# A change to a kernel

A Trainium2 kernel in raw Bass. Each change is traced through the code before it is run; then its result is given, and at the end why.

## The inputs

From the reference program:

~~~python
kernel_name = 'mk_adj_resnorm_d2_adj_r2_282e44'
~~~

The reference program's inputs, by name, type and shape:

~~~text
x: float32 [8, 1024, 128]
adj: float32 [1024, 1024]
L0_gnn_W1: float32 [128, 256]
L0_gnn_W2: float32 [256, 512]
L0_gnn_W3: float32 [512, 128]
L1_gnn_Wg0: float32 [128, 128]
L1_gnn_bg0: float32 [128]
L1_gnn_Wg1: float32 [128, 128]
L1_gnn_bg1: float32 [128]
L1_gnn_Wih: float32 [4, 512, 128]
L1_gnn_Whh: float32 [4, 512, 128]
L1_gnn_bih: float32 [4, 512]
L1_gnn_bhh: float32 [4, 512]
~~~

## The kernel

This version passes the check below. Parts that the changes do not touch are left out, as marked.

~~~python
from collections import namedtuple
from contextlib import ExitStack
import numpy as np
import concourse.bass as bass
import concourse.mybir as mybir
F32 = mybir.dt.float32
F32R = mybir.dt.float32r
I32 = mybir.dt.int32
ALU = mybir.AluOpType
ACT = mybir.ActivationFunctionType
P = 128
BANK = 512
BANKS = 8
HI, LO = 0, 1
# ... lines 15 to 25 left out
def build(nc, x, adj_t, w1, w2, w3, wg0, bg0, wg1, bg1, wih_t, whh_t, bih, bhh, out):
    B, N, F = x.shape
    H1, H2 = w1.shape[1], w2.shape[1]
    MT = N // P
    HALVES = N // BANK
    K2, K3 = H1 // P, H2 // P
    PAIRS = B // 2
    G4 = SKIPS * P
    assert F == P and HALVES == 2 and w3.shape[1] == F and wih_t.shape == (SKIPS, F, 4 * F)
    ctx = ExitStack()
    with ctx:
# ... lines 37 to 42 left out
        def sb(name, shape, dt, at=None):
            size = 4 * int(np.prod(shape[1:]))
            return nc.alloc_sbuf_tensor_at(name, shape, dt, offset=place(size) if at is None else at)
        KB = 1024
        adj_at = place(2 * MT * N * 4)
        adj = sb("adj", [P, 2, MT, N], F32R, adj_at)
        square = sb("square", [P, MT, N], F32, adj_at + MT * N * 4)
        xb_at = place(4 * B * N)
        xb = sb("xb", [P, B, MT, F], F32, xb_at)
        node = sb("node", [P, 2, N], F32R)
        big_at = place(32 * KB)
        y1 = sb("y1", [P, 2, N], F32R, big_at)
        h1 = sb("h1", [P, 2, MT, H1], F32R, big_at + 8 * KB)
        h2 = sb("h2", [P, 2, K3, N], F32R, big_at)
        adj_raw = sb("adj_raw", [P, MT, N], F32, big_at)
        lw = sb("lw", [P, 2, 2 * SKIPS - 1, G4], F32R, big_at)
        rowsum = sb("rowsum", [P, N], F32R, big_at + 28 * KB)
# ... lines 60 to 65 stand in the diff
        hs_at = r2_at + 8 * KB
        h0 = sb("h0", [P, 2, N], F32R, hs_at)
        r3_at = place(16 * KB)
        s3 = sb("s3", [P, 2, MT, 2, F], F32R, r3_at)
        w0_at = place(4 * 2 * (H1 + K2 * H2 + K3 * F))
        w1s = sb("w1s", [P, 2, H1], F32R, w0_at)
        w2s = sb("w2s", [P, 2, K2, H2], F32R, w0_at + 8 * H1)
        w3s = sb("w3s", [P, K3, 2, F], F32R, w0_at + 8 * (H1 + K2 * H2))
        lw_raw_at = place(4 * (2 * SKIPS - 1) * G4 + 64)
        lw_raw = sb("lw_raw", [P, 2 * SKIPS - 1, G4], F32, lw_raw_at)
        WIDE, NARROW = BANK + 2, 4 * RUN
        lstm_end = [r3_at]
        def lstm(name, shape, dt):
            at = lstm_end[0]
            lstm_end[0] += (4 * int(np.prod(shape[1:])) + 63) // 64 * 64
            return sb(name, shape, dt, at)
        ht = lstm("ht", [P, 2, N], F32R)
# ... lines 83 to 86 left out
        hstep = lstm("hstep", [P, 2, BANK], F32R)
        hstep_x = lstm("hstep_x", [P, 2, NARROW], F32R)
        assert lstm_end[0] <= lw_raw_at + 4 * (2 * SKIPS - 1) * G4 + 64
        lstm_end[0] = adj_at
        ht_last = lstm("ht_last", [P, 2, N], F32R)
# ... lines 92 to 95 left out
        hstep_last = lstm("hstep_last", [P, 2, BANK], F32R)
        assert lstm_end[0] <= adj_at + 2 * MT * N * 4
        hw_late = sb("hw_late", [P, 2, RUNS * PITCH], F32R, xb_at)
        OUT_BEFORE_LATE = 4
        assert 4 * 2 * RUNS * PITCH <= 3 * 4 * N
        wg_raw_at = place(2 * KB)
        wg_raw = sb("wg_raw", [P, 4, F], F32, wg_raw_at)
        wgs = sb("wgs", [P, 2, 2, F], F32R)
        cross_at = place(2 * KB)
        bparts = sb("bparts", [P, 2, 2, F], F32R, cross_at)
        bias0 = [sb("bias0_a", [P, BANK], F32, cross_at), sb("bias0_b", [P, BANK], F32, wg_raw_at)]
        brow = sb("brow", [P, 2, F], F32R)
        ident_f = sb("ident_f", [P, P], F32)
        ones = sb("ones", [P, P], F32R)
        lb_raw = sb("lb_raw", [P, 2, SKIPS * 4], F32)
        lb = sb("lb", [P, SKIPS * 4], F32)
        sel = sb("sel", [P, 4], F32)
        stats = sb("stats", [P, 16, 6], F32)
        mv = sb("mv", [P, 16, 2], F32)
        took_wait = sb("took_wait", [P, 2], F32)
        newton = sb("newton", [P, 3, 16], F32)
        assert top[0] <= nc.sbuf_usable_end
# ... lines 118 to 124 stand in the diff
        w0_in = sem("w0_in")
        lw_in = sem("lw_in")
        eye_set = sem("eye_set")
        const_set = sem("const_set")
        own = sem("own")
        ln_step = sem("ln_step")
        cell_step = sem("cell_step")
        sq_done = sem("sq_done")
        sq_act = sem("sq_act")
        adj_used = sem("adj_used")
        a_mm, a_hi, a_lo = sem("a_mm"), sem("a_hi"), sem("a_lo")
        a_ln = sem("a_ln")
        b_mm, b_hi, b_lo = sem("b_mm"), sem("b_hi"), sem("b_lo")
        acc_step = sem("acc_step")
        acc_hi, acc_lo = sem("acc_hi"), sem("acc_lo")
        sum_mm, sum_hi, sum_lo = sem("sum_mm"), sem("sum_hi"), sem("sum_lo")
        bias_mm, bias_set = sem("bias_mm"), sem("bias_set")
        bias_add = sem("bias_add")
        lw_hi, lw_lo = sem("lw_hi"), sem("lw_lo")
        gate_mm = sem("gate_mm")
        gate_act = sem("gate_act")
        cell_done = sem("cell_done")
        tanh_done = sem("tanh_done")
        h_done = sem("h_done")
        runs_set = sem("runs_set")
        fin_mm = sem("fin_mm")
        fin_add = sem("fin_add")
        shift_set = sem("shift_set")
        out_ready = sem("out_ready")
        half_ready = sem("half_ready")
        out_done = sem("out_done")
        A1, P1, A2, P2, P3, A3 = HALVES, MT * H1 // BANK, HALVES * K2, HALVES * K3, 2 * HALVES, MT // 2
        A_MM = A1 + P1 + A2 + P2 + P3
        A_LO = A_MM + 1
# ... lines 159 to 166 stand in the diff
        assert K3 == 4 and len(TAIL_UNITS) == P2 + P3
        def tail_unit(j, *unit):
            return j * A_MM + A1 + P1 + A2 + TAIL_UNITS.index(unit)
        assert A_MM_PAIR % BANKS == 0
        def a_lo_of(q):
            if q < 0:
                return a_lo_of(q + A_MM_PAIR) - A_LO_PAIR
            if q >= 2 * A_MM:
# ... lines 175 to 180 stand in the diff
        B_MM = 8
        GB = 6
        def splits(slot):
            return slot < B - 1
        def b_lo_of(slot, r):
            return r + 1 + (r >= 6 and splits(slot))
        Step = namedtuple("Step", "stream p s w0 n back held")
        WINDOWS = {1: BANK, 2: N // 2, 3: 4 * RUN, 4: 3 * RUN}
        X, Y, Z = 0, 1, 2
        def step(stream, p, s, w0=0, back=None, held=False):
            return Step(stream, p, s, w0, WINDOWS[p], (2 if stream == X else 1) if back is None else back, held)
        def finished_by(item, begun):
# ... lines 193 to 196 left out
        SLOT = [step(Y, 1, 0), ("stats", 3), ("adj_x", 0, 0, 8), ("ahead",), step(X, 3, 0),
                ("adj_x", 1, 0, 8), step(X, 3, 1), ("wg0", 0), ("wg0", 1), ("ahead",), step(X, 3, 2),
                ("adj_h", 0, 0, 4), ("adj_h", 0, 4, 8), ("ahead",), step(X, 4, 0), ("ahead",),
                step(Y, 1, 0, BANK), ("ahead",), step(X, 4, 1), ("ahead",), ("adj_h", 1, 0, 6),
# ... lines 201 to 203 left out
        DRAIN = [("adj_x", 0, 0, 4), step(Y, 1, 0, held=True), step(X, 3, 0), ("adj_x", 0, 4, 8),
                ("ahead",), ("adj_x", 1, 0, 4), step(Y, 1, 0, BANK), ("adj_x", 1, 4, 8),
# ... lines 206 to 209 left out
        LAST = [step(Z, 1, 0), step(Y, 3, 1, back=2, held=True), step(Z, 1, 0, BANK),
# ... lines 211 to 305 left out
        def span(u):
            return slice(0, u.n)
        def h_in(slot, back):
            return ht_last if slot - back == B - 1 else ht
        def runs_in(slot, back):
            return hw_last if slot - back == B - 1 else hw_late if slot - back == B - 2 else hw
        def full_in(slot, back):
            return hfull_last if slot - back == B - 1 else hfull_late if slot - back == B - 2 else hfull
# ... lines 314 to 327 left out
        def spread(of, first, rows):
            return bass.AP(tensor=of, offset=first, ap=[[int(np.prod(of.shape[1:])), P], *rows,
                                                        [1, PER_BLOCK], [PER_BLOCK, RUN]])
        def half_of_runs(part, odd):
            return part.rearrange("q (a b s v) -> q s b a v", a=PER_BLOCK, s=2, v=PITCH)[:, odd, :, :, 0:RUN]
        def loop_slot_steps_match():
            for slot in (LOOP0, LOOP0 + 1):
                for k in range(len(steps_of(slot))):
                    assert needs(slot, k) == needs(slot + 2, k)
        loop_slot_steps_match()
        def whh(p):
            return SKIPS + p - 2
        def f32(ap):
            return ap.bitcast(F32)
# ... lines 342 to 358 stand in the diff
            sp.dma_start(lb_raw[:, 0, :], bih).then_inc(lw_in, 16)
            sp.dma_start(lb_raw[:, 1, :], bhh).then_inc(lw_in, 16)
            sp.dma_start(lw_raw[:, 0:SKIPS, :], wih_t.rearrange("s f g -> f s g")).then_inc(lw_in, 16)
            sp.dma_start(lw_raw[:, SKIPS:, :], whh_t[1:].rearrange("s f g -> f s g")).then_inc(lw_in, 16)
            sp.wait_ge(a_mm, PAIRS * A_MM_PAIR - A3)
            for m in range(MT):
                sp.dma_start(adj_raw[:, m, :], adj_t[m * P:(m + 1) * P, :]).then_inc(adj_in[m], 16)
            with sp.Fori(0, B - 1) as b:
                sp.wait_ge(out_ready, b + 1)
                sp.dma_start(out[bass.ds(b, 1)].rearrange("b (t p) c -> p (b t) c", p=P),
                             xb[:, bass.ds(b, 1)].rearrange("p b t c -> p (b t) c")
                             ).then_inc(out_done, 16)
            for v, done in ((0, (out_ready, B)), (1, (half_ready, 1))):
                sp.wait_ge(*done)
                sp.dma_start(out[B - 1].rearrange("(t p) c -> p t c", p=P)[:, 4 * v:4 * v + 4, :],
                             xb[:, B - 1, 4 * v:4 * v + 4, :]).then_inc(out_done, 16)
            sp.wait_ge(out_done, 16 * (B + 1))
        @block.gpsimd
        def _(pool):
            nc.gpsimd.memset(ident_f[:], 1.0).then_inc(eye_set, 1)
            pool.wait_ge(eye_set, 1)
            nc.gpsimd.affine_select(out=ident_f[:], in_=ident_f[:], compare_op=ALU.is_equal, fill=0.0,
                                    base=0, pattern=[[-1, P]], channel_multiplier=1).then_inc(eye_set, 1)
            back = 1
            for slot in range(back, SLOTS):
                steps = steps_of(slot)
                ready = max(k for k, u in enumerate(steps) if u.p == 1 and u.back == back)
                if slot - back < B - 2:
                    ready = max([ready] + [k for k, u in enumerate(steps) if (u.p, u.s) == (4, 2)])
                if slot - back == B - 2:
                    pool.wait_ge(out_done, 16 * OUT_BEFORE_LATE)
                pool.wait_ge(h_done, AHEAD["unit"][slot] + ready + 1)
                of, to = h_in(slot, back), runs_in(slot, back)
                for i in (HI, LO):
                    last = nc.gpsimd.tensor_copy(half_of_runs(to[:, i, :], 0), f32(spread(of, i * N, [[N // 2, 2]])))
                last.then_inc(runs_set, 1)
        @block.tensor
        def _(pe):
            def product(dst, stat, mov, start, stop):
                pe.matmul(dst, stat(HI), mov(HI), start=start, stop=False)
                pe.matmul(dst, stat(HI), mov(LO), start=False, stop=False)
                return pe.matmul(dst, stat(LO), mov(HI), start=False, stop=stop)
            def adj_by(dst, src, half, m0=0, m1=MT, tile_ready=None):
                for m in range(m0, m1):
                    if tile_ready is not None:
                        tile_ready(m)
                    last = product(dst, lambda i: src(i, m),
                                   lambda i: adj[:, i, m, half * BANK:(half + 1) * BANK], m == 0, m == MT - 1)
# ... lines 407 to 441 stand in the diff
                            bank_free(q)
                            def x_tile(i, m):
                                return node[:, i, m * P:(m + 1) * P]
                            m0 = 0
                            if (j, half) == (1, 0):
                                m0 = MT // 2
                                adj_by(ps[:, q % BANKS, :], x_tile, half, 0, m0)
                                turn_half(0, 1)
                            adj_by(ps[:, q % BANKS, :], x_tile, half, m0).then_inc(a_mm, 1)
# ... lines 451 to 463 stand in the diff
                    for half in range(HALVES):
# ... lines 465 to 471 stand in the diff
                    y2_unit = h1_unit + P1
                    for what, half, g in TAIL_UNITS:
# ... lines 474 to 480 stand in the diff
                            last.then_inc(a_mm, 1)
# ... lines 482 to 488 stand in the diff
                        elif half == 0:
                            turn_half(j, half)
                        q += 1
# ... lines 492 to 498 stand in the diff
                        for t in range(2):
                            nt = (2 * u + t) * P
                            dst = ps[:, (q + u) % BANKS, 2 * t * F:(2 * t + 2) * F]
                            for a, b in ((HI, HI), (HI, LO), (LO, HI)):
                                last = pe.matmul(dst, adj[:, a, m, nt:nt + P],
                                                 s3[:, b, m, :, :].rearrange("p j c -> p (j c)"),
                                                 start=(m == 0 and t == 0 and (a, b) == (HI, HI)),
                                                 stop=(m == MT - 1 and a == LO), skip_group_check=True)
                        if m == MT - 1:
                            last.then_inc(a_mm, 1)
# ... lines 509 to 514 stand in the diff
            def bias_product(dst, stat, mov, start):
                return pe.matmul(dst, stat, mov, start=start, stop=True)
            def pe_slot(slot, turn):
                waited = [-1]
                def lo_reached(n):
                    if n > waited[0]:
                        waited[0] = n
                        pe.wait_ge(b_lo, ahead("lo", slot, turn, B_PRE + n))
                def bank_free(r):
                    if r >= 2:
                        lo_reached(b_lo_of(slot, r - 2))
                    elif slot == 0 and r == 1:
                        pe.wait_ge(a_lo, A_PRE + PAIRS * A_LO_PAIR)
                    elif slot >= 3:
                        pe.wait_ge(fin_add, ahead("fin", slot, turn, r - 1))
                def mm_unit(r):
                    return ps[:, GB + r % 2, :]
                if slot == 0:
                    pe.wait_ge(a_lo, A_PRE + PAIRS * A_LO_PAIR - 1)
                if 0 < slot < B:
                    lo_reached(0)
                k, gate, n_fin, begun = 0, 0, 0, False
                for item in items(slot):
                    if isinstance(item, Step) or item[0] == "ahead":
# ... lines 539 to 541 left out
                        if u.p == 1:
                            lo_reached(0)
                        names = gates_of(u.s)
                        reads = needs(slot, k)
                        def gate_bank(a):
                            return ps[:, (AHEAD["gate"][slot] + gate + a) % GB, 0:u.n]
# ... lines 548 to 574 left out
                    elif item[0] == "adj_x":
                        _, half, m0, m1 = item
# ... lines 577 to 584 left out
                    elif item[0] == "wg0":
# ... lines 586 to 588 left out
                        for t in range(4):
                            nt = (4 * v + t) * P
                            dst = mm_unit(2 + v)[:, t * F:(t + 1) * F]
# ... lines 592 to 594 left out
                    elif item[0] == "rowsum":
                        pe.wait_ge(acc_lo, 1)
                        pe.wait_ge(const_set, 1)
                        for half in range(HALVES):
                            cols = slice(half * BANK, (half + 1) * BANK)
# ... lines 600 to 611 left out
                    elif item[0] == "adj_h":
                        _, half, m0, m1 = item
                        if m0 == 0:
                            bank_free(4 + half)
                        def h_tile_ready(m):
                            lo_reached(b_lo_of(slot, 2 + m // 4))
                        last = adj_by(mm_unit(4 + half), lambda i, m: node[:, i, m * P:(m + 1) * P], half,
# ... lines 619 to 621 left out
                    elif item[0] == "wg1":
                        half = item[1]
                        bank_free(6 + half)
                        lo_reached(b_lo_of(slot, 4 + half))
                        cols = slice(half * BANK, (half + 1) * BANK)
                        product(mm_unit(half), lambda i: wgs[:, i, 1, :], lambda i: z[:, i, cols],
                                True, False)
                        bias_product(mm_unit(half), brow[:, 1, :], rowsum[:, cols], False).then_inc(b_mm, 1)
                    elif item[0] == "fin":
                        _, v, back = item
# ... lines 632 to 635 left out
                        if slot < B:
                            lo_reached(b_lo_of(slot, 6 + v))
                        else:
                            lo_reached(0)
                            pe.wait_ge(fin_add, ahead("fin", slot, turn, n_fin - 1))
                        for t in range(4):
                            at = (2 * v + t // 2) * OPEN_BLOCK + t % 2 * P
                            last = pe.transpose(mm_unit(v)[:, t * F:(t + 1) * F], full_in(slot, back)[:, at:at + P],
                                                ident_f[:])
                        last.then_inc(fin_mm, 1)
                        n_fin += 1
            slots(pe, pe_slot)
        @block.scalar
        def _(act):
            def x_hi(batch, done):
# ... lines 651 to 685 stand in the diff
                    for half in range(HALVES):
# ... lines 687 to 694 stand in the diff
                            hi_part(h2[:, HI, g, cols], ACT.Relu)
                        elif what == TURNED:
                            act.wait_ge(a_mm, mm0 + (q + 1))
                            nc.scalar.activation(
# ... lines 699 to 704 stand in the diff
                    act.wait_ge(adj_used, (PAIRS - 1) * (MT - 1) + (m + 1))
                else:
                    act.wait_ge(a_mm, PAIRS * A_MM_PAIR)
                nc.scalar.activation(adj[:, HI, m, :], adj_raw[:, m, :], ACT.Copy).then_inc(b_hi, 1)
            act.wait_ge(acc_step, ADDED - 1)
            nc.scalar.activation(h0[:, HI, :], tile_sum[:], ACT.Copy).then_inc(acc_hi, 1)
            def act_slot(slot, turn):
                def hi_part(r, dst, func):
                    act.wait_ge(b_mm, ahead("mm", slot, turn, r + 1))
                    nc.scalar.activation(dst, ps[:, GB + r % 2, :], func).then_inc(b_hi, 1)
                k, gate, begun, n_ended = 0, 0, [], 0
                for item in items(slot):
                    if isinstance(item, Step):
# ... lines 718 to 720 left out
                        if back is not None:
                            act.wait_ge(h_done, ahead("unit", slot, turn, k - back + 1))
                        for g in gates_of(u.s):
                            act.wait_ge(gate_mm, ahead("gate", slot, turn, gate + 1))
                            col = (u.p - 1) * 4 + g
                            nc.scalar.activation(gates_in(u.stream)[:, g, at],
                                                 ps[:, (AHEAD["gate"][slot] + gate) % GB, 0:u.n],
# ... lines 728 to 737 left out
                    if item[0] == "weights":
                        act.wait_ge(lw_in, 16 * 8)
                        act.wait_ge(b_lo, MT)
                        for i in range(LW):
                            nc.scalar.activation(lw[:, HI, i, :], lw_raw[:, i, :], ACT.Copy).then_inc(lw_hi, 1)
                    cols = None if len(item) == 1 else slice(item[1] * BANK, (item[1] + 1) * BANK)
                    if item[0] == "adj_x" and item[3] == MT:
                        hi_part(item[1], z[:, HI, cols], ACT.Copy)
                    elif item[0] == "rowsum":
                        act.wait_ge(sum_mm, 1)
                        nc.scalar.activation(h0[:, HI, :], ps[:, 0:2, :].rearrange("p a c -> p (a c)"),
                                             ACT.Copy).then_inc(sum_hi, 1)
                    elif item[0] == "bias":
                        act.wait_ge(bias_mm, 1)
                        for v in range(2):
                            nc.scalar.activation(bias0[v][:], ps[:, v, :], ACT.Copy).then_inc(bias_set, 1)
                    elif item[0] == "wg0":
                        act.wait_ge(bias_add, ahead("bias", slot, turn, item[1] + 1))
                        nc.scalar.activation(node[:, HI, cols], ps[:, GB + item[1], :], ACT.Relu).then_inc(b_hi, 1)
# ... lines 757 to 769 left out
        def _(dve):
            def lo_part(dst, src, hi, done):
                nc.vector.tensor_tensor(dst, src, f32(hi), ALU.subtract).then_inc(done, 1)
# ... lines 773 to 777 left out
            def x_lo(batch, done):
                src = xb[:, batch:batch + 1] if isinstance(batch, int) else xb[:, bass.ds(batch, 1)]
                lo_part(node[:, LO, :], src.rearrange("p b t c -> p (b t c)"), node[:, HI, :], done)
# ... lines 781 to 785 left out
            def group_stats(groups, at, rows_last=None):
# ... lines 787 to 789 left out
                for g, _ in groups:
# ... lines 791 to 804 left out
                for i in range(NEWTON):
                    dve.wait_ge(ln_step, at + (5 + 3 * i))
                    nc.vector.scalar_tensor_tensor(out=t, in0=y, scalar=-0.5, in1=v, op0=ALU.mult,
                                                   op1=ALU.mult).then_inc(ln_step, 1)
                    dve.wait_ge(ln_step, at + (5 + 3 * i + 1))
                    nc.vector.tensor_tensor(t, t, y, ALU.mult).then_inc(ln_step, 1)
                    dve.wait_ge(ln_step, at + (5 + 3 * i + 2))
                    nc.vector.scalar_tensor_tensor(out=y, in0=t, scalar=1.5, in1=y, op0=ALU.add,
                                                   op1=ALU.mult).then_inc(ln_step, 1)
            def scale_rows(groups, at, done):
                dve.wait_ge(ln_step, at + LN_STEPS)
                for g, rows in groups:
# ... lines 817 to 838 stand in the diff
                    w3s[:, :, HI, :], a_lo)
            def pair(it, first=False):
                if not first:
# ... lines 842 to 861 stand in the diff
                                h1[:, HI, 2 * u:2 * u + 2, :].rearrange("p t g -> p (t g)"), a_lo)
                        q, n_hi = q + 1, n_hi + 1
                    if j == 0 and not first:
                        scale_rows(pair_rows(it - 1), (it - 1) * LN_STEPS, a_ln)
                    for half in range(HALVES):
                        for k in range(K2):
                            hi_ready()
# ... lines 869 to 884 stand in the diff
                            hi_ready()
                            hi = s3[:, HI, 4 * half:4 * half + 4, j, :]
                            lo_part(s3[:, LO, 4 * half:4 * half + 4, j, :], bank().rearrange("p (t c) -> p t c", t=4),
                                    hi, a_lo)
                        q, n_hi = q + 1, n_hi + 1
            def pair_sums(it):
                for u in range(A3):
                    q = 2 * A_MM + u
                    dve.wait_ge(a_mm, it * A_MM_PAIR + (q + 1))
                    rows = xb[:, pick(it * 2, 2), 2 * u:2 * u + 2, :]
                    nc.vector.tensor_tensor(rows, rows, ps[:, q % BANKS, :].rearrange(
                        "p (t j c) -> p j t c", t=2, j=2), ALU.add).then_inc(a_lo, 1)
            def pair_rows(it):
                return [(MT * j + t, xb[:, pick(it * 2 + j, 1), t, :].rearrange("p b c -> p (b c)"))
                        for j in range(2) for t in range(MT)]
            def pair_stats(it):
                dve.wait_ge(a_lo, it * A_LO_PAIR + (A_PRE + A_LO_PAIR))
                group_stats(pair_rows(it), it * LN_STEPS)
            pair(0, first=True)
# ... lines 904 to 912 left out
            nc.vector.tensor_tensor(wgs[:, LO, :, :], wg_raw[:, 0:2, :], f32(wgs[:, HI, :, :]), ALU.subtract)
            nc.vector.tensor_tensor(bparts[:, LO, :, :], wg_raw[:, 2:4, :], f32(bparts[:, HI, :, :]),
# ... lines 915 to 918 left out
            nc.vector.scalar_tensor_tensor(out=brow[:].rearrange("p a c -> p (a c)"),
                                           in0=f32(bparts[:, LO, :, :]).rearrange("p a c -> p (a c)"),
# ... lines 921 to 926 left out
            for m in range(MT):
                for n in range(1 if m == 0 else m + 2, min(m + 3, ADDED)):
                    dve.wait_ge(adj_in[n], 32)
# ... lines 930 to 940 left out
            def dve_slot(slot, turn):
                def hi_ready(n):
                    dve.wait_ge(b_hi, ahead("lo", slot, turn, B_PRE + n))
# ... lines 944 to 948 left out
                for item in items(slot):
                    if isinstance(item, Step):
# ... lines 951 to 966 left out
                        for v in finished_by(u, begun):
# ... lines 968 to 979 left out
                            if v.s < v.p - 1:
                                to = hstep_in(v.stream)[:, :, span(v)]
                                hi, lo = to[:, HI], to[:, LO]
                            elif v.p == 1:
# ... lines 984 to 986 left out
                                hi, lo = to[:, HI], to[:, LO]
                            elif v.p == 2:
                                hi, lo = (half_of_runs(runs_in(slot, v.back)[:, i, :], 1) for i in (HI, LO))
                                h = spread(gates_in(v.stream), GO * WIDE, [[N // BLOCKS, 2]])
                            else:
                                hi, lo = (runs_in(slot, v.back)[:, i, :].rearrange(
                                    "q (w s v) -> q s w v", s=3, v=PITCH)[:, 2, :, 0:RUN] for i in (HI, LO))
                                h = h.rearrange("q (w v) -> q w v", v=RUN)
                            nc.vector.tensor_copy(hi, h).then_inc(cell_step, 1)
# ... lines 996 to 998 left out
                            if (v.p, v.s) == (3, 2):
                                dve.wait_ge(h_done, ahead("unit", slot, turn, n_ended))
                                hi, lo = (f32(runs_in(slot, v.back)[:, i, :]).rearrange(
# ... lines 1002 to 1015 left out
                    cols = None if len(item) == 1 else slice(item[1] * BANK, (item[1] + 1) * BANK)
# ... lines 1017 to 1046 left out
                    elif item[0] == "fin":
                        _, v, back = item
# ... lines 1049 to 1051 left out
                        nc.vector.tensor_tensor(rows, rows, ps[:, GB + v, :], ALU.add).then_inc(fin_add, 1)
# ... lines 1053 to 1106 left out
~~~

## The check

Each version is built for the chip and then run in the instruction-level simulator with its race detector on. The run must end, and the outputs must be finite and agree with the reference within bounds. A version can fail by a data race, a semaphore race, a deadlock, NaN or inf, wrong values, a read of memory that it has not written, or a refusal by the build. The simulator fills memory that was never written with NaN and refuses most reads of bytes that still belong to an earlier tile.

## Change 1, to the kernel above

~~~diff
--- before.py
+++ after.py
@@ -60,6 +60,8 @@
         r2_at = place(16 * KB)
         y2 = sb("y2", [P, 2, K2, N], F32R, r2_at)
         s3t = sb("s3t", [P, N], F32, r2_at)
+        node_b = sb("node_b", [P, 2, N], F32R, r2_at + 8 * KB)
+        assert 4 * (H1 + K2 * H2 + K3 * F) <= 8 * KB
         w0_raw = sb("w0_raw", [P, H1 + K2 * H2 + K3 * F], F32, r2_at)
         tile_sum = sb("tile_sum", [P, N], F32, r2_at + 4 * N)
         z = sb("z", [P, 2, N], F32R, r2_at)
@@ -118,7 +120,9 @@
         ps = ctx.enter_context(nc.psum_tensor("ps", [P, BANKS, BANK], F32))
         def sem(name):
             return ctx.enter_context(nc.semaphore(name))
-        x0_in = sem("x0_in")
+        x_first_in = [sem("x0_first_in"), sem("x1_first_in")]
+        x_rest_in = [sem("x0_rest_in"), sem("x1_rest_in")]
+        adj0_left_in = sem("adj0_left_in")
         xr_in = sem("xr_in")
         adj_in = [sem(f"adj_in{m}") for m in range(MT)]
         w1_in = sem("w1_in")
@@ -159,8 +163,13 @@
         A_MM_PAIR, A_LO_PAIR = 2 * A_MM + A3, 2 * A_LO + A3
         A_HI = A_LO - HALVES
         A_HI_PAIR = 2 * A_HI
-        A_PRE = 1 + MT + 2
-        W1_AT = 5
+        PRE = ["adj0 left", "x0 first", "adj0 right", "x1 first", "adj1", "x0 rest", "adj2", "x1 rest", "adj3", "adj4",
+               "w1", "adj5", "adj6", "adj7", "w2 w3"]
+        X_FIRST = 2
+        ACT_SQUARES = (1, 2, 4, 6)
+        A_PRE = len(PRE) - 1
+        def prepared(name):
+            return PRE.index(name) + 1
         H2_UNIT, S3_UNIT, TURNED = 0, 1, 2
         TAIL_UNITS = ([(H2_UNIT, 0, g) for g in range(K3)] + [(H2_UNIT, 1, 0), (H2_UNIT, 1, 1), (S3_UNIT, 0, 0), (H2_UNIT, 1, 2), (H2_UNIT, 1, 3),
                       (TURNED, 0, 0), (S3_UNIT, 1, 0), (TURNED, 1, 0)])
@@ -175,6 +184,12 @@
                 return 2 * A_LO + (q - 2 * A_MM) + 1
             j, r = divmod(q, A_MM)
             return j * A_LO + r + 1 + (r >= A1 + P1 + A2)
+        def a_lo_of_first(q):
+            if q < 0:
+                return 0
+            if q >= A_MM + A1:
+                return a_lo_of(q)
+            return q - A_MM + A1 + 2 if q >= A_MM else q + 2 + (A1 if q >= A1 else 0)
         LW = 2 * SKIPS - 1
         B_PRE = MT
         ADDED = 7
@@ -342,17 +357,23 @@
         block = ctx.enter_context(nc.Block())
         @block.sync
         def _(sp):
-            for m in range(MT):
-                if m == 1:
-                    sp.dma_start(xb[:, 0], x[0].rearrange("(t p) c -> p t c", p=P)).then_inc(x0_in, 16)
-                if m == W1_AT:
+            def load_x(j, tiles, landed):
+                sp.dma_start(xb[:, j, tiles], x[j].rearrange("(t p) c -> p t c", p=P)[:, tiles]).then_inc(landed, 16)
+            for half, landed in ((0, adj0_left_in), (1, adj_in[0])):
+                cols = slice(half * BANK, (half + 1) * BANK)
+                sp.dma_start(square[:, 0, cols], adj_t[0:P, cols]).then_inc(landed, 16)
+                load_x(half, slice(0, X_FIRST), x_first_in[half])
+            for m in range(1, MT):
+                sp.dma_start(square[:, m, :], adj_t[m * P:(m + 1) * P, :]).then_inc(adj_in[m], 16)
+                if m in (1, 3):
+                    load_x(m // 2, slice(X_FIRST, MT), x_rest_in[m // 2])
+                if m == 4:
                     sp.dma_start(w0_raw[:, 0:H1], w1).then_inc(w1_in, 16)
-                sp.dma_start(square[:, m, :], adj_t[m * P:(m + 1) * P, :]).then_inc(adj_in[m], 16)
             sp.dma_start(w0_raw[:, H1:H1 + K2 * H2].rearrange("p (k g) -> p k g", k=K2),
                          w2.rearrange("(k p) g -> p k g", p=P)).then_inc(w0_in, 16)
             sp.dma_start(w0_raw[:, H1 + K2 * H2:].rearrange("p (k g) -> p k g", k=K3),
                          w3.rearrange("(k p) g -> p k g", p=P)).then_inc(w0_in, 16)
-            for b in range(1, B):
+            for b in range(2, B):
                 sp.dma_start(xb[:, b], x[b].rearrange("(t p) c -> p t c", p=P)).then_inc(xr_in, 16)
             for k, small in enumerate((wg0, wg1, bg0, bg1)):
                 sp.dma_start(wg_raw[:, k, :], small).then_inc(lw_in, 16)
@@ -407,35 +428,47 @@
                 return last
             def pair_products(it, first=False):
                 waited = [-A_PRE]
+                lo_of = a_lo_of_first if first else a_lo_of
                 def lo_reached(n):
                     if n > waited[0]:
                         waited[0] = n
                         pe.wait_ge(a_lo, it * A_LO_PAIR + (A_PRE + n))
                 def bank_free(q):
-                    lo_reached(a_lo_of(q - BANKS))
+                    if first and q < A_MM and q % BANKS in (A_MM % BANKS, A_MM % BANKS + 1):
+                        lo_reached(lo_of(A_MM + q % BANKS - A_MM % BANKS))
+                    elif first and A_MM <= q - BANKS < A_MM + A1:
+                        lo_reached(lo_of(q - 2 * BANKS))
+                    else:
+                        lo_reached(lo_of(q - BANKS))
                 def turn_half(j, half):
                     q = tail_unit(j, TURNED, half, 0)
                     bank_free(q)
-                    lo_reached(a_lo_of(tail_unit(j, S3_UNIT, half, 0)))
+                    lo_reached(lo_of(tail_unit(j, S3_UNIT, half, 0)))
                     for t in range(4):
                         nt = (4 * half + t) * P
                         last = pe.transpose(ps[:, q % BANKS, t * F:(t + 1) * F], s3t[:, nt:nt + P], ident_f[:])
                     last.then_inc(a_mm, 1)
                 for j in range(2):
                     q = j * A_MM
-                    if j == 1:
+                    if j == 1 and not first:
                         lo_reached(a_lo_of(A1 + P1 + A2 - 1) + 1)
-                    elif first:
-                        lo_reached(1 - A_PRE)
-                    if first and j == 0:
-                        for m in range(MT):
-                            lo_reached(1 + (m + 1) + (m >= W1_AT) - A_PRE)
+                    if first:
+                        def prepared_by_now(name):
+                            lo_reached(prepared(name) - A_PRE)
+                        def both_halves(of, q0, m):
                             for half in range(HALVES):
-                                last = product(ps[:, half, :], lambda i: node[:, i, m * P:(m + 1) * P],
+                                if m == 0:
+                                    prepared_by_now(("adj0 left", "adj0 right")[half])
+                                last = product(ps[:, (q0 + half) % BANKS, :], lambda i: of[:, i, m * P:(m + 1) * P],
                                                lambda i: adj[:, i, m, half * BANK:(half + 1) * BANK],
                                                m == 0, m == MT - 1)
                                 if m == MT - 1:
                                     last.then_inc(a_mm, 1)
+                        for m in range(MT) if j == 0 else ():
+                            prepared_by_now("x0 first" if m == 0 else f"adj{m}")
+                            both_halves(node, 0, m)
+                            prepared_by_now("x1 first" if m < X_FIRST else "x1 rest")
+                            both_halves(node_b, A_MM, m)
                         q += HALVES
                     else:
                         for half in range(HALVES):
@@ -451,13 +484,16 @@
                             q += 1
                     lo_reached(0)
                     per = BANK // H1
+                    y_in = node if first and j == 1 else y1
                     for u in range(P1):
                         bank_free(q)
-                        lo_reached(a_lo_of(j * A_MM + u * per * P // BANK))
+                        lo_reached(lo_of(j * A_MM + u * per * P // BANK))
                         for t in range(per):
                             nt = (u * per + t) * P
+                            if first and (j, u, t) == (1, 0, per - 1):
+                                turn_half(0, 1)
                             last = product(ps[:, q % BANKS, t * H1:(t + 1) * H1],
-                                           lambda i: y1[:, i, nt:nt + P], lambda i: w1s[:, i, :], True, True)
+                                           lambda i: y_in[:, i, nt:nt + P], lambda i: w1s[:, i, :], True, True)
                         last.then_inc(a_mm, 1)
                         q += 1
                     h1_unit = j * A_MM + A1
@@ -465,7 +501,7 @@
                         for k in range(K2):
                             bank_free(q)
                             def h1_ready(m):
-                                lo_reached(a_lo_of(h1_unit + m // per))
+                                lo_reached(lo_of(h1_unit + m // per))
                             adj_by(ps[:, q % BANKS, :], lambda i, m: h1[:, i, m, k * P:(k + 1) * P], half,
                                    tile_ready=h1_ready if half == 0 and k == 0 else None).then_inc(a_mm, 1)
                             q += 1
@@ -474,7 +510,7 @@
                         cols = slice(half * BANK, (half + 1) * BANK)
                         if what == H2_UNIT:
                             bank_free(q)
-                            lo_reached(a_lo_of(y2_unit + (half + 1) * K2 - 1))
+                            lo_reached(lo_of(y2_unit + (half + 1) * K2 - 1))
                             for k in range(K2):
                                 last = product(ps[:, q % BANKS, :], lambda i: w2s[:, i, k, g * P:(g + 1) * P],
                                                lambda i: y2[:, i, k, cols], k == 0, k == K2 - 1)
@@ -482,7 +518,7 @@
                         elif what == S3_UNIT:
                             bank_free(q)
                             for k in range(K3):
-                                lo_reached(a_lo_of(tail_unit(j, H2_UNIT, half, k)))
+                                lo_reached(lo_of(tail_unit(j, H2_UNIT, half, k)))
                                 last = product(ps[:, q % BANKS, :], lambda i: w3s[:, k, i, :],
                                                lambda i: h2[:, i, k, cols], k == 0, k == K3 - 1)
                             last.then_inc(a_mm, 1)
@@ -492,7 +528,7 @@
                 for m in range(MT):
                     if m == 1:
                         turn_half(1, 1)
-                    lo_reached(a_lo_of(tail_unit(1, TURNED, m // 4, 0)))
+                    lo_reached(lo_of(tail_unit(1, TURNED, m // 4, 0)))
                     for u in range(A3):
                         if m == 0:
                             bank_free(q + u)
@@ -509,6 +545,8 @@
                     if m < MT - 1:
                         last.then_inc(adj_used, 1)
             pe.wait_ge(eye_set, 2)
+            for _ in range(18):
+                pe.transpose(ps[:, BANKS - 3, 0:P], ident_f[:], ident_f[:])
             pair_products(0, first=True)
             with pe.Fori(1, PAIRS) as it:
                 pair_products(it)
@@ -651,35 +689,56 @@
                 src = xb[:, batch:batch + 1] if isinstance(batch, int) else xb[:, bass.ds(batch, 1)]
                 nc.scalar.activation(node[:, HI, :], src.rearrange("p b t c -> p (b t c)"),
                                      ACT.Copy).then_inc(done, 1)
-            act.wait_ge(x0_in, 16)
-            nc.scalar.activation(node[:, HI, :], xb[:, 0].rearrange("p t c -> p (t c)"),
-                                 ACT.Copy).then_inc(a_hi, 1)
-            for m in range(MT):
-                if m == W1_AT:
+            def adj_hi(m, cols, squared):
+                if squared is None:
+                    nc.scalar.activation(square[:, m, cols], square[:, m, cols], ACT.Square).then_inc(sq_act, 1)
+                    act.wait_ge(sq_act, m // 2 + 2 if m > 1 else m + 1)
+                else:
+                    act.wait_ge(sq_done, squared)
+                nc.scalar.activation(adj[:, HI, m, cols], square[:, m, cols], ACT.Copy).then_inc(a_hi, 1)
+            def x_part_hi(dst, src):
+                nc.scalar.activation(dst, src.rearrange("p t c -> p (t c)"), ACT.Copy).then_inc(a_hi, 1)
+            first, rest = slice(0, X_FIRST), slice(X_FIRST, MT)
+            adj_hi(0, slice(0, BANK), 1)
+            act.wait_ge(x_first_in[0], 16)
+            x_part_hi(node[:, HI, 0:X_FIRST * P], xb[:, 0, first])
+            act.wait_ge(adj_in[0], 16)
+            adj_hi(0, slice(BANK, N), None)
+            act.wait_ge(x_first_in[1], 16)
+            x_part_hi(node_b[:, HI, 0:X_FIRST * P], xb[:, 1, first])
+            for m in range(1, MT):
+                if m in ACT_SQUARES:
+                    act.wait_ge(adj_in[m], 16)
+                adj_hi(m, slice(0, N), None if m in ACT_SQUARES else (m + 1) // 2)
+                if m in (1, 2):
+                    act.wait_ge(x_rest_in[m - 1], 16)
+                    x_part_hi((node, node_b)[m - 1][:, HI, X_FIRST * P:], xb[:, m - 1, rest])
+                if m == 4:
                     act.wait_ge(w1_in, 16)
                     nc.scalar.activation(w1s[:, HI, :], w0_raw[:, 0:H1], ACT.Copy).then_inc(a_hi, 1)
-                if m % 2:
-                    act.wait_ge(adj_in[m], 16)
-                    nc.scalar.activation(square[:, m, :], square[:, m, :], ACT.Square).then_inc(sq_act, 1)
-                    act.wait_ge(sq_act, m // 2 + 1)
-                else:
-                    act.wait_ge(sq_done, m // 2 + 1)
-                nc.scalar.activation(adj[:, HI, m, :], square[:, m, :], ACT.Copy).then_inc(a_hi, 1)
             act.wait_ge(w0_in, 32)
             nc.scalar.activation(w2s[:, HI, :, :].rearrange("p k g -> p (k g)"), w0_raw[:, H1:H1 + K2 * H2],
                                  ACT.Copy)
             nc.scalar.activation(w3s[:, :, HI, :], w0_raw[:, H1 + K2 * H2:].rearrange("p (k g) -> p k g", k=K3),
                                  ACT.Copy).then_inc(a_hi, 1)
-            with act.Fori(0, PAIRS) as it:
+            def pair(it, first=False):
                 for j in range(2):
                     mm0 = it * A_MM_PAIR + j * A_MM
                     q = 0
+                    after_a1 = mm0 + (A1 if first and j == 0 else 0)
                     def hi_part(dst, func):
                         act.wait_ge(a_mm, mm0 + (q + 1))
                         nc.scalar.activation(dst, ps[:, (j * A_MM + q) % BANKS, :], func).then_inc(a_hi, 1)
-                    for half in range(HALVES):
+                    for half in range(HALVES) if not first or j == 0 else ():
                         hi_part(y1[:, HI, half * BANK:(half + 1) * BANK], ACT.Copy)
                         q += 1
+                    if first and j == 0:
+                        for half in range(HALVES):
+                            act.wait_ge(a_mm, A1 + half + 1)
+                            nc.scalar.activation(node[:, HI, half * BANK:(half + 1) * BANK],
+                                                 ps[:, (A_MM + half) % BANKS, :], ACT.Copy).then_inc(a_hi, 1)
+                    mm0 = after_a1
+                    q = A1
                     for u in range(P1):
                         hi_part(h1[:, HI, 2 * u:2 * u + 2, :].rearrange("p t g -> p (t g)"), ACT.Relu)
                         q += 1
@@ -687,8 +746,9 @@
                         for k in range(K2):
                             hi_part(y2[:, HI, k, half * BANK:(half + 1) * BANK], ACT.Copy)
                             q += 1
-                    act.wait_ge(xr_in, 16 * (B - 1))
-                    x_hi((it * 2 + (j + 1)) % B, a_hi)
+                    if not first or j == 1:
+                        act.wait_ge(xr_in, 16 * (B - 2))
+                        x_hi((it * 2 + (j + 1)) % B, a_hi)
                     for what, half, g in TAIL_UNITS:
                         cols = slice(half * BANK, (half + 1) * BANK)
                         if what == H2_UNIT:
@@ -699,6 +759,9 @@
                                 s3[:, HI, 4 * half:4 * half + 4, j, :], ps[:, (j * A_MM + q) % BANKS, :].rearrange(
                                     "p (t c) -> p t c", t=4), ACT.Copy).then_inc(a_hi, 1)
                         q += 1
+            pair(0, first=True)
+            with act.Fori(1, PAIRS) as it:
+                pair(it)
             for m in range(MT):
                 act.wait_ge(adj_in[m], 32)
                 if m < MT - 1:
@@ -817,22 +880,40 @@
                     last = nc.vector.tensor_scalar(rows, rows, mv[:, g, 0:1], newton[:, 1, g:g + 1],
                                                    ALU.subtract, ALU.mult)
                 last.then_inc(done, 1)
-            def square_tile(m):
-                dve.wait_ge(adj_in[m], 16)
-                nc.vector.tensor_tensor(square[:, m, :], square[:, m, :], square[:, m, :],
+            def square_part(landed, m, cols):
+                dve.wait_ge(landed, 16)
+                nc.vector.tensor_tensor(square[:, m, cols], square[:, m, cols], square[:, m, cols],
                                         ALU.mult).then_inc(sq_done, 1)
-            square_tile(0)
-            dve.wait_ge(a_hi, 1)
-            lo_part(node[:, LO, :], xb[:, 0].rearrange("p t c -> p (t c)"), node[:, HI, :], a_lo)
-            for m in range(MT):
-                if m % 2 and m + 1 < MT:
-                    square_tile(m + 1)
-                if m == W1_AT:
-                    dve.wait_ge(a_hi, 1 + m + 1)
+            def adj_lo(m, cols):
+                lo_part(adj[:, LO, m, cols], square[:, m, cols], adj[:, HI, m, cols], a_lo)
+            def x_part_lo(dst, src, hi):
+                lo_part(dst, src.rearrange("p t c -> p (t c)"), hi, a_lo)
+            left, right = slice(0, BANK), slice(BANK, N)
+            tail = slice(X_FIRST * P, N)
+            square_part(adj0_left_in, 0, left)
+            dve.wait_ge(a_hi, prepared("adj0 left"))
+            adj_lo(0, left)
+            dve.wait_ge(a_hi, prepared("x0 first"))
+            x_part_lo(node[:, LO, 0:X_FIRST * P], xb[:, 0, 0:X_FIRST], node[:, HI, 0:X_FIRST * P])
+            dve.wait_ge(a_hi, prepared("adj0 right"))
+            adj_lo(0, right)
+            dve.wait_ge(a_hi, prepared("x1 first"))
+            x_part_lo(node_b[:, LO, 0:X_FIRST * P], xb[:, 1, 0:X_FIRST], node_b[:, HI, 0:X_FIRST * P])
+            for m in range(1, MT):
+                if m == 2:
+                    square_part(adj_in[3], 3, slice(0, N))
+                dve.wait_ge(a_hi, prepared(f"adj{m}"))
+                adj_lo(m, slice(0, N))
+                if m in (1, 2):
+                    dve.wait_ge(a_hi, prepared(f"x{m - 1} rest"))
+                    of = (node, node_b)[m - 1]
+                    x_part_lo(of[:, LO, tail], xb[:, m - 1, X_FIRST:], of[:, HI, tail])
+                if m in (3, 4):
+                    square_part(adj_in[2 * m - 1], 2 * m - 1, slice(0, N))
+                if m == 4:
+                    dve.wait_ge(a_hi, prepared("w1"))
                     lo_part(w1s[:, LO, :], w0_raw[:, 0:H1], w1s[:, HI, :], a_lo)
-                dve.wait_ge(a_hi, 1 + (m + 1) + (m >= W1_AT))
-                lo_part(adj[:, LO, m, :], square[:, m, :], adj[:, HI, m, :], a_lo)
-            dve.wait_ge(a_hi, A_PRE)
+            dve.wait_ge(a_hi, prepared("w2 w3"))
             nc.vector.tensor_tensor(w2s[:, LO, :, :].rearrange("p k g -> p (k g)"), w0_raw[:, H1:H1 + K2 * H2],
                                     f32(w2s[:, HI, :, :]).rearrange("p k g -> p (k g)"), ALU.subtract)
             lo_part(w3s[:, :, LO, :], w0_raw[:, H1 + K2 * H2:].rearrange("p (k g) -> p k g", k=K3),
@@ -842,20 +923,28 @@
                     pair_sums(it - 1)
                     pair_stats(it - 1)
                 for j in range(2):
-                    hi0 = it * A_HI_PAIR + (A_PRE + j * A_HI)
+                    hi0 = it * A_HI_PAIR + (A_PRE + j * A_HI) + (first and j == 0)
                     q = 0
                     n_hi = 0
                     def bank():
                         return ps[:, (j * A_MM + q) % BANKS, :]
                     def hi_ready():
                         dve.wait_ge(a_hi, hi0 + (n_hi + 1))
-                    for half in range(HALVES):
+                    for half in range(HALVES) if not first or j == 0 else ():
                         hi_ready()
                         cols = slice(half * BANK, (half + 1) * BANK)
                         lo_part(y1[:, LO, cols], bank(), y1[:, HI, cols], a_lo)
                         q, n_hi = q + 1, n_hi + 1
                         if half == 0 and j == 0 and not first:
                             inverse_root(pair_rows(it - 1), (it - 1) * LN_STEPS)
+                    if first and j == 0:
+                        for half in range(HALVES):
+                            hi_ready()
+                            cols = slice(half * BANK, (half + 1) * BANK)
+                            lo_part(node[:, LO, cols], ps[:, (A_MM + half) % BANKS, :], node[:, HI, cols], a_lo)
+                            n_hi += 1
+                    elif first:
+                        q, n_hi = A1, A1
                     for u in range(P1):
                         hi_ready()
                         lo_relu(h1[:, LO, 2 * u:2 * u + 2, :].rearrange("p t g -> p (t g)"), bank(),
@@ -869,16 +958,17 @@
                             cols = slice(half * BANK, (half + 1) * BANK)
                             lo_part(y2[:, LO, k, cols], bank(), y2[:, HI, k, cols], a_lo)
                             q, n_hi = q + 1, n_hi + 1
-                    hi_ready()
-                    x_lo((it * 2 + (j + 1)) % B, a_lo)
-                    n_hi += 1
+                    if not first or j == 1:
+                        hi_ready()
+                        x_lo((it * 2 + (j + 1)) % B, a_lo)
+                        n_hi += 1
                     for what, half, g in TAIL_UNITS:
                         cols = slice(half * BANK, (half + 1) * BANK)
                         if what == H2_UNIT:
                             hi_ready()
                             lo_relu(h2[:, LO, g, cols], bank(), h2[:, HI, g, cols], a_lo)
                         elif what == S3_UNIT:
-                            dve.wait_ge(a_mm, it * A_MM_PAIR + (j * A_MM + q + 1))
+                            dve.wait_ge(a_mm, it * A_MM_PAIR + (j * A_MM + q + 1 + (A1 if first and j == 0 else 0)))
                             nc.vector.tensor_copy(s3t[:, cols], bank()).then_inc(a_lo, 1)
                             n_hi -= 1
                         else:
~~~

### Trace

1. Hunks in order.
 - SBUF: `node_b` (8 KiB) is added at `r2_at + 8 * KB`.
 - Semaphores: `x0_in` goes; two `x_first_in`, two `x_rest_in` and `adj0_left_in` come.
 - Constants: `PRE`, `X_FIRST`, `ACT_SQUARES`; `A_PRE` becomes `len(PRE) - 1`; `a_lo_of_first` is new.
 - Sync queue: adj tile 0 is loaded in two halves, batches 0 and 1 in two parts each, and `xr_in` covers batches from 2.
 - TensorE: the first pair runs adj by x for both batches together (banks 0, 1, 6, 7); bank waits change; `turn_half(0, 1)` moves into P1; 18 transposes go to bank 5.
 - ScalarE: new preparation order; `pair` is peeled for the first trip; adj·x1 is written to `node`.
 - VectorE: the same order, and shifted counts.

2. Sizes. `"p t g -> p (t g)"` with `2 * u:2 * u + 2` gives H1 = 256, and K3 = 4 gives H2 = 512. So A1=2, P1=4, A2=4, P2=8, P3=4, A3=4, A_MM=22, A_LO=23, pair totals 48 (mm), 50 (lo), 42 (hi). `PRE` has 15 names, A_PRE = 14. Question: does the off-by-one break later pairs? Preparation gives 15 on `a_lo`. The first pair omits the x step at j=0, so it adds 49. 15+49 = 64 = 14+50. For `a_hi`, 15+41 = 56 = 14+42. Later pairs start from the right bases, and the slots' `A_PRE + PAIRS * A_LO_PAIR` holds.

3. Preparation order. ScalarE: adj0 left, x0 first, adj0 right, x1 first, adj1, x0 rest, adj2, x1 rest, adj3, adj4, w1, adj5, adj6, adj7, w2 w3. VectorE makes its `a_lo` increments in the same order. Both equal `PRE`, so `prepared(name)` is exact on both semaphores.

4. Squares. ScalarE squares adj0 right, 1, 2, 4, 6; its waits on `sq_act` are 1, 2, then `m // 2 + 2` = 3, 4, 5, which match the counts. VectorE squares adj0 left, 3, 5, 7, giving `sq_done` 1..4; ScalarE waits 1, and `(m + 1) // 2` = 2, 3, 4. Could the two engines wait on each other? Tile 3 is squared at VectorE's m=2 before its wait on adj2, needing only a_hi 6, which ScalarE gives at m=1. Tile 5 follows adj3 (a_hi 9), which ScalarE produces after sq_done 2. Tile 7 comes before VectorE's w1 wait. No cycle.

5. DMA. `adj_in[0]` takes the right half (16) and the later reload (32), so `adj_in[m], 32` still holds. `x_rest_in[m // 2]` for m=1, 3 is index 0, 1; ScalarE waits `[m - 1]` for m=1, 2. `xr_in` gets B-2 loads and the wait is `16 * (B - 2)`. VectorE's reads of `xb` come after ScalarE's wait, through `a_hi`. The Trainium skill's DMA page says only the full count proves landing; every wait asks for it.

6. `node_b` bytes. `w0_raw` is 4*(256+1024+512) = 7168 bytes, below 8 KiB, so no overlap. `y2` LO is the same 8 KiB. VectorE writes `y2` LO after a_hi, after ScalarE's wait for the A2 unit, which TensorE issues after all `node_b` products (a_mm 4). Closed. `y2` HI over `w0_raw`: TensorE's A2 waits `h1_ready`, a_lo 20, above 15, so VectorE's reads of the raw weights are finished.

7. First products. `waited` starts at -14; `prepared` 2 gives a wait of a_lo>=2, then half 1 waits 3, x1 first 4. m=1 waits 5 and reads columns 128..255, inside X_FIRST. m=2 waits 7 (x0 rest is 6), then 8 for `node_b`. m=7 waits 14. Four open groups sit in four different banks, so no `first_mm` clears another. Increments: node 1, 2; `node_b` 3, 4.

8. `node` overwritten with adj·x1. ScalarE waits `A1 + half + 1` = 3, 4; by a_mm 2 all reads of x0 in `node` are complete, matmuls completing in order. It reads banks 22%8 = 6 and 7. VectorE waits a_hi 15+3 = 18, 19, which are precisely ScalarE's counts after y1's 16, 17. One PSUM operand per subtraction, legal. At j=1, P1 reads `node` after lo_of(22) = 4, lo_of(23) = 5, that is a_lo 18, 19.

9. `a_lo_of_first` values: q=0→2 (16), q=2→6 (20), q=21→25 (39), q=24→26 (40). Actual: 15, y1 17, node 19, h1 23, y2 27, tail 39, then h1 of batch 1 at 40. Equal. From r=10 at j=1 the extra count matches the x step kept there.

10. `bank_free`. q=6, 7 wait for the early units in banks 6, 7. Suspicion: q=14, 15 take the same branch, waiting only a_lo 18, 19, although q=6, 7 last used those banks. q=14 is H2 (1,0), and before its product comes `lo_reached(lo_of(y2_unit + (half + 1) * K2 - 1))` = lo_of(9), a_lo 27, past lo_of(6) and lo_of(7). The gap is covered; q=15 follows it. q=30, 31 wait lo_of(14), lo_of(15), the true last users, as 22, 23 ran early. q=24 waits lo_of(16).

11. a_mm order. j=0: q=2 is 5, q=20 is 23. In j=1 `turn_half(0, 1)` is issued inside u=0 before its increment: 24, then u=0 gives 25. ScalarE: TURNED waits mm0 2+22 = 24, then 22+3 = 25. VectorE's S3 wait adds A1: q=16 → 19, q=20 → 23. The turn writes bank 5 while bank 0 holds a finished t=0; each t has its own start, so a bit clear does no harm. It waits lo_of(20), a_lo 38, reachable without later TensorE work.

12. VectorE at j=1: hi0 = 14+21 = 35, n_hi = 2, first wait 38. After j=0 a_hi is 15+22 = 37, so 38 is h1 of batch 1. ScalarE's x_hi for batch 2 overwrites `node` only after y2's a_mm, hence after P1 read it. `h1` of batch 1 lands over `h2` after a_mm 25, past S3's 23.

13. Other items. The s3t half 1 is transposed before `y2` of batch 1 is written, TensorE order and a_mm giving it. The warm-up transposes read `ident_f` after `eye_set` 2; bank 5's next writer is q=5 on TensorE itself, and readers wait for its a_mm. Peeled `pair(0, first=True)` has Python integers and later trips `Fori(1, PAIRS)`; for those, after_a1 equals mm0 and q = A1 is unchanged. Some unseen lines might still name `x0_in` or `W1_AT`; none of the printed lines does.

14. Weighing: the counts, banks and aliases agree at the first, middle and last units tried. The riskiest new access is TensorE's write of banks 6 and 7 at q=14, 15 with a weak `bank_free`, closed by the `lo_reached` on lo_of(9). The forecast is that the version will pass.

Verdict before the run: it passes the check (chance of passing: 90 in 100).

### Result

The version passed the check. It also gave the right result on a Trainium2 chip.

## Why change 1 passed

A near version failed with a semaphore race:

~~~text
SemaphoreRace: Activation (I-4209) waits for semaphore $100 x0_in >= 16, which can be met by SP (I-104) (incremented it to 16) and also by SP (I-106) (incremented it to 32): on hardware the wait may pass after either.
~~~

From that version to this one (the hunks that bear on the fault; 5 others are left out):

~~~diff
--- before.py
+++ after.py
@@ -121,5 +121,6 @@
         def sem(name):
             return ctx.enter_context(nc.semaphore(name))
-        x0_in, x1_in = sem("x0_in"), sem("x1_in")
+        x_first_in = [sem("x0_first_in"), sem("x1_first_in")]
+        x_rest_in = [sem("x0_rest_in"), sem("x1_rest_in")]
         adj0_left_in = sem("adj0_left_in")
         xr_in = sem("xr_in")
@@ -356,14 +358,14 @@
         @block.sync
         def _(sp):
-            x0 = x[0].rearrange("(t p) c -> p t c", p=P)
+            def load_x(j, tiles, landed):
+                sp.dma_start(xb[:, j, tiles], x[j].rearrange("(t p) c -> p t c", p=P)[:, tiles]).then_inc(landed, 16)
             for half, landed in ((0, adj0_left_in), (1, adj_in[0])):
                 cols = slice(half * BANK, (half + 1) * BANK)
-                tiles = slice(0, X_FIRST) if half == 0 else slice(X_FIRST, MT)
                 sp.dma_start(square[:, 0, cols], adj_t[0:P, cols]).then_inc(landed, 16)
-                sp.dma_start(xb[:, 0, tiles], x0[:, tiles]).then_inc(x0_in, 16)
+                load_x(half, slice(0, X_FIRST), x_first_in[half])
             for m in range(1, MT):
                 sp.dma_start(square[:, m, :], adj_t[m * P:(m + 1) * P, :]).then_inc(adj_in[m], 16)
-                if m == 1:
-                    sp.dma_start(xb[:, 1], x[1].rearrange("(t p) c -> p t c", p=P)).then_inc(x1_in, 16)
+                if m in (1, 3):
+                    load_x(m // 2, slice(X_FIRST, MT), x_rest_in[m // 2])
                 if m == 4:
                     sp.dma_start(w0_raw[:, 0:H1], w1).then_inc(w1_in, 16)
@@ -699,18 +699,19 @@
             def x_part_hi(dst, src):
                 nc.scalar.activation(dst, src.rearrange("p t c -> p (t c)"), ACT.Copy).then_inc(a_hi, 1)
+            first, rest = slice(0, X_FIRST), slice(X_FIRST, MT)
             adj_hi(0, slice(0, BANK), 1)
-            act.wait_ge(x0_in, 16)
-            x_part_hi(node[:, HI, 0:X_FIRST * P], xb[:, 0, 0:X_FIRST])
+            act.wait_ge(x_first_in[0], 16)
+            x_part_hi(node[:, HI, 0:X_FIRST * P], xb[:, 0, first])
             act.wait_ge(adj_in[0], 16)
             adj_hi(0, slice(BANK, N), None)
-            act.wait_ge(x0_in, 32)
-            x_part_hi(node[:, HI, X_FIRST * P:], xb[:, 0, X_FIRST:])
+            act.wait_ge(x_first_in[1], 16)
+            x_part_hi(node_b[:, HI, 0:X_FIRST * P], xb[:, 1, first])
             for m in range(1, MT):
-                if m % 2:
+                if m in ACT_SQUARES:
                     act.wait_ge(adj_in[m], 16)
-                adj_hi(m, slice(0, N), None if m % 2 else m // 2 + 1)
-                if m == 1:
-                    act.wait_ge(x1_in, 16)
-                    x_part_hi(node_b[:, HI, :], xb[:, 1])
+                adj_hi(m, slice(0, N), None if m in ACT_SQUARES else (m + 1) // 2)
+                if m in (1, 2):
+                    act.wait_ge(x_rest_in[m - 1], 16)
+                    x_part_hi((node, node_b)[m - 1][:, HI, X_FIRST * P:], xb[:, m - 1, rest])
                 if m == 4:
                     act.wait_ge(w1_in, 16)
~~~

The near version broke at the split load of batch 0. The near version put both parts on one semaphore: `sp.dma_start(xb[:, 0, tiles], x0[:, tiles]).then_inc(x0_in, 16)` ran for both halves, with no wait between, and ScalarE asked `act.wait_ge(x0_in, 16)` before reading `xb[:, 0, 0:X_FIRST]`. The message names I-104 and I-106 on SP as increments that could each meet that wait (to 16 and to 32).

The rule is in the message, and the Trainium skill's DMA page supports it: completion is not FIFO per issuing engine, and two DMAs in flight on one semaphore can fill each other's count.

Here `load_x(half, slice(0, X_FIRST), x_first_in[half])` and `x_rest_in[m // 2]` give each of the four parts its own semaphore, each waited for at 16. Adjacency tile 0's halves are likewise separate, on `adj0_left_in` and `adj_in[0]`; the latter's second increment, the reload, is held behind `sp.wait_ge(a_mm, PAIRS * A_MM_PAIR - A3)`. The waits on `w0_in` and `xr_in` ask for the totals, 32 and `16 * (B - 2)`.

The reordered preparation stays consistent because `PRE` matches the increments of both `a_hi` and `a_lo`.

The trace in hindsight. The forecast was right. Step 5 came nearest to the deciding point: it matched some of the loads with their semaphores and counts, but did not ask whether two unordered loads share one, the fault of the near version. Steps 2, 3, 9, 10 and 11 carry the rest; recounted, preparation ends at 15, the first pair adds 49 to `a_lo` and 41 to `a_hi`, and q=14 is covered by `a_lo` 27. Step 13 left open whether unseen lines still name `x0_in` or `W1_AT`; the build and run settle that for every line executed.

To carry over. When one load is split into several DMAs that may be in flight together, check that every wait for a single part has a semaphore no other unordered part increments; a shared one is sound when the wait asks for the total, or when each increment it does not count is ordered after the wait or after the increments it counts.
